# A change to a kernel

A Trainium2 kernel in Tile. Each change is traced through the code before it is run; then its result is given, and at the end why.

## The inputs

From the reference program:

~~~python
kernel_name = 'mk_gnn_resnorm_d1_gnn_r16_9d0d69'
_drawn_inputs = setup_inputs
def setup_inputs(seed: int=0):
    np.random.seed(seed)
    _w = jnp.asarray
    def _rec_inputs():
        import jax
        import jax.numpy as jnp
        _gk = jax.random.key(seed)
        x = -0.0003713 + 1 * jax.random.normal(jax.random.fold_in(_gk, 1), (6250, 256), jnp.float32)
        src = jax.random.randint(jax.random.fold_in(_gk, 2), (100000,), 0, 6250, jnp.int32)
        dst = jax.random.randint(jax.random.fold_in(_gk, 3), (100000,), 0, 6250, jnp.int32)
        _o = jnp.argsort(dst, stable=True)
        src = src[_o]
        dst = dst[_o]
        return (x, src, dst)
    x, src, dst = _rec_inputs()
    def _L0_gnn_setup():
        import jax, jax.numpy as jnp
        import numpy as np
        N_NODES = 3125
        def _gcn_layer(h_in, W, b, src, dst, norm_edge, n_nodes):
            h = h_in @ W
            msg = h[src] * norm_edge[:, None]
            agg = jax.ops.segment_sum(msg, dst, num_segments=n_nodes)
            return agg + b
        key = jax.random.key(seed)
        ks = jax.random.split(key, 8)
        n, c_in, c_out = (N_NODES, 256, 256)
        hid = 2 * c_out
        E = 50000
        x = jax.random.normal(ks[0], (n, c_in), dtype=jnp.float32)
        edge_index = jax.random.randint(ks[1], (2, E), 0, n, dtype=jnp.int64)
        def glorot(k, fan_in, fan_out):
            s = jnp.sqrt(6.0 / (fan_in + fan_out)).astype(jnp.float32)
            return jax.random.uniform(k, (fan_in, fan_out), jnp.float32, -s, s)
        return {'x': x, 'edge_index': edge_index, 'W1': glorot(ks[2], c_in, hid), 'b1': jnp.zeros((hid,), jnp.float32), 'W2': glorot(ks[3], hid, hid), 'b2': jnp.zeros((hid,), jnp.float32), 'W3': glorot(ks[4], hid, c_out), 'b3': jnp.zeros((c_out,), jnp.float32)}
    _L0_gnn_all = _L0_gnn_setup()
    _L0_gnn_in = {k: v for k, v in _L0_gnn_all.items() if k in ('W1', 'b1', 'W2', 'b2', 'W3', 'b3')}
    del _L0_gnn_all
    return {'x': x, 'src': src, 'dst': dst, 'L0_gnn_W1': _L0_gnn_in['W1'], 'L0_gnn_b1': _L0_gnn_in['b1'], 'L0_gnn_W2': _L0_gnn_in['W2'], 'L0_gnn_b2': _L0_gnn_in['b2'], 'L0_gnn_W3': _L0_gnn_in['W3'], 'L0_gnn_b3': _L0_gnn_in['b3']}
def setup_inputs(seed=0):
    import zlib
    import numpy as np
    out = dict(_drawn_inputs(seed))
    spreads = {'L0_gnn_b1': (0.0, 0.267), 'L0_gnn_b2': (0.0, 0.1), 'L0_gnn_b3': (0.0, 0.1)}
    factors = {'L0_gnn_W1': 8.0}
    for name, (base, spread) in spreads.items():
        noise = np.random.default_rng([zlib.crc32(name.encode()), seed]).standard_normal(out[name].shape)
        drawn = base * np.exp(spread * noise) if base else spread * noise
        out[name] = jnp.asarray(drawn.astype(out[name].dtype))
    for name, factor in factors.items():
        out[name] = (out[name] * factor).astype(out[name].dtype)
    return out
~~~

## The kernel

This version passes the check below. Parts that the changes do not touch are left out, as marked.

~~~python
from collections import deque
from contextlib import ExitStack
import concourse.bass as bass
import concourse.tile as tile
from concourse import mybir
from concourse.bass import ds
from concourse.masks import make_identity
from concourse._compat import with_exitstack
F32 = mybir.dt.float32
F32R = mybir.dt.float32r
BF16 = mybir.dt.bfloat16
I32 = mybir.dt.int32
U8 = mybir.dt.uint8
AF = mybir.ActivationFunctionType
ALU = mybir.AluOpType
DVE = mybir.EngineType.DVE
SP = mybir.EngineType.SP
POOL = mybir.EngineType.Pool
ACT = mybir.EngineType.Activation
P = 128
EPS = 1e-5
Q = 125
KF = 16
CAP = KF * P
GRP = 10
SOON = 2
LATE = 6
HOTS = 4
PIECE = 5
SPLIT_ROWS = (11, 7, 11)
LOANED = 4
RETURN = 6
SHORT = 5
COPIED = 3
ALONE_COPIED = 3
SPARE = 1
COUNTING = 3
FEW = 22
BOTH_FROM = 26
BOTH_LAG = 5
SPLIT = ((0, 0, BOTH_LAG), (1, 2, 8), (3, 4, 9))
EXTRA = 0
TEAM = 3
TEAMS = 4
HOME = 19
MANY = 29
ALONE = 2
G = 5
GB = Q // G
WIDE = 5
EVEN = Q // 16 * 16
def by_rows(queue, tile_rows, dram_rows, store=False):
    for s in (slice(0, EVEN), slice(EVEN, Q)):
        if store:
            queue.dma_start(out=dram_rows[s], in_=tile_rows[s])
        else:
            queue.dma_start(out=tile_rows[s], in_=dram_rows[s])
@with_exitstack
def general_path(ctx: ExitStack, tc: tile.TileContext, x, flat, wts, load_w3, room, out):
    nc = tc.nc
    w1_sb, w2_sb, w3_sb, b1, b2_sb, b3 = wts
    N, C = x.shape
    HID = w1_sb.shape[2]
    EC = flat.shape[1]
    E = flat.shape[0] * EC
    NB = (N + P - 1) // P
    NPAD = NB * P
    NBIN = NB + 1
    LAST = N - (NB - 1) * P
    NCH = (E + NB * (P - 1)) // P
    NST = NCH + 2
    KC = C // P
    KH = HID // P
    const = ctx.enter_context(tc.tile_pool(name="const", bufs=1))
    dram = ctx.enter_context(tc.tile_pool(name="dram", bufs=1, space=bass.MemoryType.DRAM))
    table0 = dram.tile([NPAD, C], F32, name="table0")
    table1 = dram.tile([NPAD, HID], F32, name="table1")
    table2 = dram.tile([NPAD, C], F32, name="table2")
    binned = dram.tile([P * NST, 1], I32, name="binned")
    b1_sb = const.tile([P, HID], F32, name="b1_sb")
    nc.scalar.dma_start(out=b1_sb, in_=bass.AP(tensor=b1.tensor, offset=b1.offset, ap=[[0, P], [1, HID]]))
    b3_sb = const.tile([P, C], F32, name="b3_sb")
    nc.scalar.dma_start(out=b3_sb, in_=bass.AP(tensor=b3.tensor, offset=b3.offset, ap=[[0, P], [1, C]]))
    agg = const.tile([P, NB, HID], F32, name="agg")
    dinv = const.tile([P, NB], F32, name="dinv")
    ident = const.tile([P, P], F32, name="ident")
    make_identity(nc, ident)
    cols_i = const.tile([P, P], I32, name="cols_i")
    nc.gpsimd.iota(cols_i, pattern=[[1, P]], base=0, channel_multiplier=0)
    cols = const.tile([P, P], F32, name="cols")
    nc.vector.tensor_copy(cols, cols_i)
    ones = const.tile([P, P], F32, name="ones")
    nc.vector.memset(ones, 1.0)
    sidx = const.tile([P, NST], I32, name="sidx")
    dlo = const.tile([P, NST], F32, name="dlo")
    blk_of = const.tile([1, NST], I32, name="blk_of")
    with tc.tile_pool(name="edges", bufs=1) as ep, \
            tc.tile_pool(name="scan", bufs=1) as sp, \
            tc.tile_pool(name="xin", bufs=4) as xp, \
            tc.tile_pool(name="ps_small", bufs=1, space=bass.MemoryType.PSUM) as pss:
        both = room[:, :2 * EC].bitcast(I32).rearrange("p (c t) -> p c t", t=2)
        nc.sync.dma_start(out=both, in_=flat)
        src_i = ep.tile([P, EC], I32, name="src_i", tag="e1")
        nc.vector.tensor_copy(src_i, both[:, :, 0])
        dst_i = ep.tile([P, EC], I32, name="dst_i", tag="e0")
        nc.vector.tensor_copy(dst_i, both[:, :, 1])
        pad = ep.tile([P, NST], I32, name="pad", tag="g0")
        nc.gpsimd.memset(pad, N * 256 + P)
        nc.sync.dma_start(out=binned.rearrange("(p g) o -> p (g o)", p=P), in_=pad)
        upper = ep.tile([P, P], F32, name="upper")
        part_i = ep.tile([P, 1], I32, name="part_i")
        nc.gpsimd.iota(part_i, pattern=[[0, 1]], base=0, channel_multiplier=1)
        part = ep.tile([P, 1], F32, name="part")
        nc.vector.tensor_copy(part, part_i)
        nc.vector.tensor_scalar(upper, cols, part, None, op0=ALU.is_gt)
        upper_eq = ep.tile([P, P], F32, name="upper_eq")
        nc.vector.tensor_scalar(upper_eq, cols, part, None, op0=ALU.is_ge)
        blk_i = ep.tile([P, EC], I32, name="blk_i", tag="e2")
# ... lines 119 to 125 left out
        cnt = ep.tile([P, NBIN], F32, name="cnt")
        for b in range(NBIN):
            eq = sp.tile([P, EC], BF16, name="eq")
            nc.vector.tensor_scalar(eq, blk, float(b), None, op0=ALU.is_equal, op1=ALU.add,
                                    accum_out=cnt[:, b:b + 1])
        tot_ps = pss.tile([P, NBIN], F32, name="tot_ps")
        nc.tensor.matmul(tot_ps, lhsT=ones, rhs=cnt, start=True, stop=True)
        tot_i = ep.tile([P, NBIN], I32, name="tot_i")
        nc.vector.tensor_scalar(tot_i, tot_ps, float(P - 1), None, op0=ALU.add)
        nch_i = ep.tile([P, NBIN], I32, name="nch_i")
        nc.vector.tensor_single_scalar(nch_i, tot_i, 7, op=ALU.logical_shift_right)
        nch = ep.tile([P, NBIN], F32, name="nch")
        nc.vector.tensor_copy(nch, nch_i)
        end = ep.tile([P, NBIN], F32, name="end")
        nc.vector.tensor_tensor_scan(end, ones[:, :NBIN], nch, 0.0, op0=ALU.mult, op1=ALU.add)
        first = ep.tile([P, NBIN], F32, name="first")
        nc.vector.tensor_sub(first, end, nch)
        before_ps = pss.tile([P, NBIN], F32, name="before_ps")
        nc.tensor.matmul(before_ps, lhsT=upper, rhs=cnt, start=True, stop=True)
        base = ep.tile([P, NBIN], F32, name="base")
        nc.vector.tensor_scalar(base, first, float(P), -1.0, op0=ALU.mult, op1=ALU.add)
        off = ep.tile([P, NBIN], F32, name="off")
# ... lines 148 to 150 left out
        for b in range(NBIN):
            mask = sp.tile([P, EC], I32, name="mask")
            nc.vector.tensor_scalar(mask, blk, float(b), None, op0=ALU.is_equal)
            rank = sp.tile([P, EC], F32, name="rank")
            nc.vector.tensor_tensor_scan(rank, ones[:, 0:1].to_broadcast([P, EC]), mask, off[:, b:b + 1], op0=ALU.mult, op1=ALU.add)
            nc.vector.copy_predicated(pos, mask, rank)
        pos_i = ep.tile([P, EC], I32, name="pos_i", tag="e0")
        nc.vector.tensor_copy(pos_i, pos)
        chunk_i = ep.tile([P, EC], I32, name="chunk_i", tag="e1")
        nc.vector.tensor_single_scalar(chunk_i, pos_i, 7, op=ALU.logical_shift_right)
        row_i = ep.tile([P, EC], I32, name="row_i", tag="e2")
# ... lines 162 to 170 left out
        totc_ps = pss.tile([NB, 1], F32, name="totc_ps")
        nc.tensor.matmul(totc_ps, lhsT=cnt[:, :NB], rhs=ones[:, 0:1], start=True, stop=True)
        totc_i = ep.tile([NB, 1], I32, name="totc_i")
        nc.vector.tensor_scalar(totc_i, totc_ps, float(P - 1), None, op0=ALU.add)
        nchc_i = ep.tile([NB, 1], I32, name="nchc_i")
        nc.vector.tensor_single_scalar(nchc_i, totc_i, 7, op=ALU.logical_shift_right)
        nchc = ep.tile([NB, 1], F32, name="nchc")
        nc.vector.tensor_copy(nchc, nchc_i)
        endc_ps = pss.tile([NB, 1], F32, name="endc_ps")
        nc.tensor.matmul(endc_ps, lhsT=upper_eq[:NB, :NB], rhs=nchc, start=True, stop=True)
        endc = ep.tile([NB, 1], F32, name="endc")
        nc.vector.tensor_copy(endc, endc_ps)
        chunk_no = ep.tile([NB, NST], I32, name="chunk_no", tag="g1")
        nc.gpsimd.iota(chunk_no, pattern=[[1, NST]], base=0, channel_multiplier=0)
        ended = ep.tile([NB, NST], F32, name="ended")
        nc.vector.tensor_scalar(ended, chunk_no, endc, None, op0=ALU.is_ge)
        for c0 in range(0, NST, 512):
            c1 = min(NST, c0 + 512)
            bo_ps = pss.tile([1, 512], F32, name="bo_ps")
            nc.tensor.matmul(bo_ps[:, :c1 - c0], lhsT=ones[:NB, 0:1], rhs=ended[:, c0:c1], start=True, stop=True)
            nc.vector.tensor_scalar(blk_of[:, c0:c1], bo_ps[:, :c1 - c0], float(NB - 1), None, op0=ALU.min)
        J = max(j for j in range(1, 25) if EC % j == 0)
        cols_b = ep.tile([P, P], BF16, name="cols_b")
        nc.vector.tensor_copy(cols_b, cols)
        lo_b = ep.tile([P, EC], BF16, name="lo_b")
        nc.vector.tensor_copy(lo_b, lo_i)
        blk_b = ep.tile([P, EC], BF16, name="blk_b")
        nc.vector.tensor_copy(blk_b, blk)
        deg_ps = pss.tile([P, NB], F32, name="deg_ps")
# ... lines 200 to 211 left out
        deg = ep.tile([P, NB], F32, name="deg")
        nc.vector.tensor_scalar(deg, deg_ps, 1.0, None, op0=ALU.add)
        root = ep.tile([P, NB], F32, name="root")
        nc.scalar.activation(root, deg, AF.Sqrt)
        nc.vector.reciprocal(dinv, root)
        real = ep.tile([P, 1], F32, name="real")
        nc.vector.tensor_scalar(real, part, float(LAST), None, op0=ALU.is_lt)
        nc.vector.tensor_mul(dinv[:, NB - 1:NB], dinv[:, NB - 1:NB], real)
        for b in range(NB):
            n = min(P, N - b * P)
            x_t = xp.tile([P, C], F32, name="x_t")
# ... lines 223 to 227 left out
        got = ep.tile([P, NST], I32, name="got", tag="g0")
        nc.sync.dma_start(out=got, in_=binned.rearrange("(p g) o -> p (g o)", p=P))
        nc.vector.tensor_single_scalar(sidx, got, 8, op=ALU.logical_shift_right)
        got_lo = ep.tile([P, NST], I32, name="got_lo", tag="g1")
# ... lines 232 to 234 left out
    onehot = ctx.enter_context(tc.tile_pool(name="onehot", bufs=6))
    work = ctx.enter_context(tc.tile_pool(name="work", bufs=2))
    small = ctx.enter_context(tc.tile_pool(name="small", bufs=4))
    ps_acc = ctx.enter_context(tc.tile_pool(name="ps_acc", bufs=4, space=bass.MemoryType.PSUM))
    ps_tr = ctx.enter_context(tc.tile_pool(name="ps_tr", bufs=2, space=bass.MemoryType.PSUM))
    ps_mm = ctx.enter_context(tc.tile_pool(name="ps_mm", bufs=2, space=bass.MemoryType.PSUM))
    AHEAD = 3
    def aggregate(table, width):
        accs = {}
        def sums(g):
            row = rows[g % len(rows)]
            nc.gpsimd.indirect_dma_start(
                out=row[:, :width], out_offset=None, in_=table,
                in_offset=bass.IndirectOffsetOnAxis(ap=sidx[:, g:g + 1], axis=0))
            hot = onehot.tile([P, P], F32, name="hot")
            nc.vector.tensor_scalar(hot, cols, dlo[:, g:g + 1], None, op0=ALU.is_equal)
            acc = ps_acc.tile([P, HID], F32, name="acc")
            nc.tensor.matmul(acc[:, :width], lhsT=hot, rhs=row[:, :width], start=True, stop=True)
            block = nc.values_load(blk_of[0:1, g:g + 1], engines=[DVE], min_val=0, max_val=NB - 1,
                                   skip_runtime_bounds_check_because="a count of ended bins, clamped to NB - 1")
            accs[g] = acc, block
# ... lines 256 to 263 left out
    def transposed(b, width):
        k_n = width // P
        z = work.tile([P, HID], F32, name="z")
        nc.scalar.activation(z[:, :width], agg[:, b, :width], AF.Copy, scale=dinv[:, b:b + 1])
        zt_ps = ps_tr.tile([P, KH, P], F32, name="zt_ps")
        for k in range(k_n):
            nc.tensor.transpose(zt_ps[:, k, :], z[:, k * P:(k + 1) * P], ident)
        zt = work.tile([P, KH, P], F32, name="zt")
        nc.vector.tensor_copy(zt[:, :k_n], zt_ps[:, :k_n])
        return zt
    aggregate(table0, C)
    for b in range(NB):
        zt = transposed(b, C)
        y_ps = ps_mm.tile([P, HID], F32, name="mm")
        for k in range(KC):
            nc.tensor.matmul(y_ps, lhsT=zt[:, k, :], rhs=w1_sb[:, k, :], start=(k == 0), stop=(k == KC - 1))
        y = work.tile([P, HID], F32, name="y")
# ... lines 281 to 285 left out
    for b in range(NB):
        zt = transposed(b, HID)
        ht_ps = ps_mm.tile([P, KH, P], F32, name="mm")
# ... lines 289 to 292 left out
        ht = work.tile([P, KH, P], F32, name="ht")
        for f in range(KH):
            nc.scalar.activation(ht[:, f, :], ht_ps[:, f, :], AF.Relu, bias=b2_sb[:, f:f + 1])
        u_ps = ps_mm.tile([P, HID], F32, name="mm")
# ... lines 297 to 301 left out
    eps = const.tile([P, 1], F32, name="eps")
    nc.vector.memset(eps, EPS)
    for b in range(NB):
        n = min(P, N - b * P)
        xr = work.tile([P, C], F32, name="xr")
        nc.sync.dma_start(out=xr[:n], in_=x[b * P:b * P + n, :])
        y = work.tile([P, HID], F32, name="y")
        nc.vector.scalar_tensor_tensor(y[:n, :C], agg[:n, b, :C], dinv[:n, b:b + 1], b3_sb[:n],
                                       op0=ALU.mult, op1=ALU.add)
        r = work.tile([P, C], F32, name="r")
        nc.vector.scalar_tensor_tensor(r[:n], y[:n, :C], 0.0, xr[:n], op0=ALU.max, op1=ALU.add)
        stats = small.tile([P, nc.vector.BN_STATS_DIM], F32, name="stats")
        nc.vector.bn_stats(stats[:n], r[:n])
        mv = small.tile([P, nc.vector.BN_AGGR_DIM], F32, name="mv")
        nc.vector.bn_aggr(mv[:n], stats[:n])
        sd = small.tile([P, 1], F32, name="sd")
        nc.scalar.activation(sd[:n], mv[:n, 1:2], AF.Sqrt, bias=eps[:n])
        rs = small.tile([P, 1], F32, name="rs")
        nc.vector.reciprocal(rs[:n], sd[:n])
        o = work.tile([P, C], F32, name="o")
        nc.vector.tensor_scalar(o[:n], r[:n], mv[:n, 0:1], rs[:n], op0=ALU.subtract, op1=ALU.mult)
        nc.scalar.dma_start(out=out[b * P:b * P + n, :], in_=o[:n])
def rows_of(room, g):
    at = g // 10 * 2560 % room.shape[1]
    return room[:Q, at:at + 2560].rearrange("p (b c) -> p b c", b=10)
@with_exitstack
def sorted_path(ctx: ExitStack, tc: tile.TileContext, x, edges, starts, found, wts, biases, room, late, out):
# ... lines 329 to 333 left out
    N, C = x.shape
    HID = w1_sb.shape[2]
    EC = d.shape[1]
    NB = N // Q
    KC = C // P
    KH = HID // P
    NG = NB // GRP
    CUTS = NB // PIECE
    const = ctx.enter_context(tc.tile_pool(name="sconst", bufs=1))
    dram = ctx.enter_context(tc.tile_pool(name="sdram", bufs=1, space=bass.MemoryType.DRAM))
    tables = [dram.tile([N + 1, w], F32, name=f"tab{i}") for i, w in enumerate((C, HID, C))]
    both_halves = dram.tile([N + 1, 2 * C], F32, name="both")
    kept = dram.tile([MANY, Q, NB * Q], U8, name="kept")
    all_parts = const.tile([P, NB, 2 * C], F32R, name="parts")
    parts = all_parts[:Q]
    src = const.tile([P, NB, KF], I32, name="ssrc")
    dlo = const.tile([P, NB, KF + 1], F32, name="sdlo")
    rest = const.tile([P, NG, 2], I32, name="rest")
    dinv = const.tile([Q, NB], F32, name="sdinv")
    NW = -(-MANY * GB // Q)
    slots = const.tile([P, NW, 2, Q], BF16, name="slots")
    ps_mat = ctx.enter_context(tc.tile_pool(name="sps_mat", bufs=1, space=bass.MemoryType.PSUM))
    mat_bank = ps_mat.tile([P, HID], F32, name="mat_ps")
    win_bank = ps_mat.tile([P, HID], F32, name="win_ps")
    ident_r = const.tile([P, P], F32R, name="ident_r")
    ident = ident_r.bitcast(F32)
    cols = const.tile([P, P], F32, name="scols")
    loops = const.tile([P, P], U8, name="loops")
    own0 = const.tile([Q, 1], F32, name="own0")
    scratch = w2_sb.rearrange("p k n -> p (k n)")
    held, idle = {}, {}
    def free(name, bank=None):
        held[name] -= 1
        if name in idle:
            idle[name].append(bank)
    def take(name, most):
        while held.get(name, 0) >= most:
            yield 1
        held[name] = held.get(name, 0) + 1
    common = deque([win_bank])
    early_copy = [None]
    def one_of_common(left):
        while len(common) <= left:
            yield 1
        return common.popleft()
    seen = 0
    def all_windows():
        nonlocal seen
        for t in range(NW):
            yield from windows(t)
            seen += 1
# ... lines 385 to 443 left out
    with tc.tile_pool(name="sdeg1", bufs=1) as dp1, tc.tile_pool(name="sdeg", bufs=2) as dp, \
            tc.tile_pool(name="ps_deg", bufs=2, space=bass.MemoryType.PSUM) as psd:
        ed = dp1.tile([P, NB, KF, 2], I32, name="ed")
        last_x = dp1.tile([P, GRP * C], F32, name="last_x")[:Q].rearrange("p (b c) -> p b c", b=GRP)
        def load_edges(eng, queue, blocks):
            for b in blocks:
                at = nc.values_load(starts[0:1, b:b + 1], engines=[eng], min_val=0, max_val=edges.shape[0] - CAP,
                                    skip_runtime_bounds_check_because="a count of edges, behind which CAP more places are filled")
                with nc.allow_non_contiguous_dma(reason="a run of edges over the partitions"):
                    queue.dma_start(out=ed[:, b], in_=edges[ds(at, CAP), :].rearrange("(p j) t -> p j t", p=P))
        def x_of(g):
            return last_x if g == NB - GRP else rows_of(room, g)
        VS = Q + 1
        same = dp1.tile([P, P], F32, name="same")
        keys_i = dp1.tile([P, G * NB], I32, name="keys_i")
        base_i = dp1.tile([P, NB], I32, name="base_i")
        low_i = dp1.tile([P, 2], I32, name="slow_i")
        low = dp1.tile([P, 2], F32, name="slow")
        ones_b = dp1.tile([P, 1], BF16, name="ones_b")
        step = dp1.tile([P, Q], F32, name="step")
        eps = const.tile([P, 1], F32, name="seps")
        zero = dp1.tile([1, HID], F32, name="szero")
        keys = const.tile([P, G * NB], BF16, name="keys")
        own_i = dp1.tile([Q, 1], I32, name="sown_i")
        member = dp1.tile([P, NB], BF16, name="member")
        hot_rest = dp1.tile([P, NG, Q], BF16, name="hot_rest")
        def numbers():
            nc.gpsimd.iota(low_i, pattern=[[-P, 2]], base=0, channel_multiplier=1)
            nc.gpsimd.iota(base_i, pattern=[[Q, NB]], base=0, channel_multiplier=0)
            nc.gpsimd.iota(keys_i, pattern=[[1, G * NB]], base=0, channel_multiplier=0)
            make_identity(nc, same)
            nc.gpsimd.iota(own_i, pattern=[[0, 1]], base=0, channel_multiplier=G)
            nc.gpsimd.memset(ones_b, 1.0)
            nc.gpsimd.memset(eps, EPS)
            nc.gpsimd.memset(zero, 0.0)
            nc.vector.tensor_copy(low, low_i)
        def beyond():
            behind = dp1.tile([P, NB], F32, name="behind")
            nc.vector.tensor_sub(behind, ends, more)
            here = dp1.tile([P, NB], F32, name="here")
# ... lines 484 to 487 left out
            place = dp1.tile([P, NG], F32, name="place")
            nc.vector.reduce_sum(place, behind.rearrange("p (g b) -> p g b", b=GRP), axis=mybir.AxisListType.X)
            place_i = dp1.tile([P, NG], I32, name="place_i")
# ... lines 491 to 495 left out
        def rest_counted():
            of = dlo[:, :, KF]
            nc.vector.tensor_tensor(of.rearrange("p (g b) -> p g b", b=GRP), rest[:, :, 1:2].to_broadcast([P, NG, GRP]),
                                    base_i.rearrange("p (g b) -> p g b", b=GRP), op=ALU.subtract)
            nc.vector.tensor_single_scalar(member, of, 0.0, op=ALU.is_ge)
            nc.vector.scalar_tensor_tensor(member, of, float(Q), member, op0=ALU.is_lt, op1=ALU.mult)
            node = dp1.tile([P, NB], F32, name="node")
            nc.vector.tensor_mul(node, of, member)
            nodes = dp1.tile([P, NG], F32, name="nodes")
            nc.vector.reduce_sum(nodes, node.rearrange("p (g b) -> p g b", b=GRP), axis=mybir.AxisListType.X)
            nc.vector.tensor_tensor(hot_rest, cols[:, :Q].unsqueeze(1).to_broadcast([P, NG, Q]),
                                    nodes.unsqueeze(2).to_broadcast([P, NG, Q]), op=ALU.is_equal)
        def counted(g):
# ... lines 509 to 511 left out
            near = dp.tile([P, 2, GRP, KF], BF16, name="near")
# ... lines 513 to 515 left out
            full = dp.tile([P, GRP, VS], BF16, name="sfull")
            nc.vector.tensor_tensor(full, every, dlo[:, gs, KF - 1:KF].to_broadcast([P, GRP, VS]), op=ALU.is_gt)
            begun = dp.tile([P, GRP, VS], BF16, name="begun")
            nc.vector.tensor_tensor(begun, every, dlo[:, gs, 0:1].to_broadcast([P, GRP, VS]), op=ALU.is_gt)
            part_ps = psd.tile([VS, GRP, KF], F32, name="part_ps")
            full_ps = psd.tile([VS, GRP], F32, name="full_ps")
# ... lines 522 to 528 left out
            below = dp.tile([VS, GRP, KF], F32, name="sbelow")
            nc.vector.tensor_scalar(below, part_ps, low[:VS, 1:2], None, op0=ALU.is_lt)
            n_part = dp.tile([VS, GRP], F32, name="n_part")
            nc.vector.reduce_sum(n_part, below, axis=mybir.AxisListType.X)
            n_below = dp.tile([VS, GRP], F32, name="n_below")
            nc.vector.scalar_tensor_tensor(n_below, full_ps, float(KF), n_part, op0=ALU.mult, op1=ALU.add)
            deg_ps = psd.tile([Q, GRP], F32, name="sdeg_ps")
            nc.tensor.matmul(deg_ps, lhsT=step[:VS, :], rhs=n_below, start=True, stop=False)
            nc.tensor.matmul(deg_ps, lhsT=hot_rest[:, g // GRP, :], rhs=member[:, gs], start=False, stop=True)
            root = dp.tile([Q, GRP], F32, name="sroot")
# ... lines 539 to 551 left out
        def in_parts(g):
            gs = slice(g, g + GRP)
            nc.scalar.copy(parts[:, gs, :C], x_of(g))
            nc.vector.tensor_sub(parts[:, gs, C:], x_of(g), parts[:, gs, :C].bitcast(F32))
# ... lines 556 to 575 left out
            def search():
                nonlocal idle_slots
                if idle_slots > 0:
                    idle_slots -= 1
                else:
                    idle_slots = next(searches) // 2
# ... lines 582 to 596 left out
    MW = -(-NB * Q // 4 // 8) * 8
    places = made, *used = [room[:Q, n * MW:(n + 1) * MW].bitcast(U8)[:, :NB * Q].rearrange("p (k v) -> p k v", v=Q)
                            for n in range(3)]
    HW = -(-WIDE * (Q + G * NB) // 2 // 4) * 4
# ... lines 601 to 612 left out
    onehot = ctx.enter_context(tc.tile_pool(name="sonehot", bufs=3))
    work = ctx.enter_context(tc.tile_pool(name="swork", bufs=2))
    small = ctx.enter_context(tc.tile_pool(name="ssmall", bufs=4))
# ... lines 616 to 618 left out
    pieces = one.enter_context(tc.tile_pool(name="spieces", bufs=5))
    def split_rows_of(stack, name, i, width):
        pool = stack.enter_context(tc.tile_pool(name=name, bufs=1))
        return deque(pool.tile([P, 2 * width], F32R, name=f"halves{n}") for n in range(SPLIT_ROWS[i]))
    split = split_rows_of(one, "sfirst_split", 0, C)
    nc.sync.dma_start(out=b1_sb, in_=bass.AP(tensor=b1.tensor, offset=b1.offset, ap=[[0, P], [1, HID]]))
    ps_cols = ctx.enter_context(tc.tile_pool(name="sps_cols", bufs=1, space=bass.MemoryType.PSUM))
    near = ps_cols.tile([P, 512], F32, name="near_cols")
    near_cols = near[:, :G * NB]
    nc.vector.tensor_copy(near_cols, keys)
    ps_sum = ctx.enter_context(tc.tile_pool(name="sps_sum", bufs=1, space=bass.MemoryType.PSUM))
    accs = [ps_sum.tile([P, HID], F32, name=f"sacc{n}") for n in range(3)]
    mm_bank = ps_sum.tile([P, HID], F32, name="smm")
    tr_bank = ps_sum.tile([P, HID], F32, name="str")
    common += accs + [mm_bank, tr_bank, mat_bank]
    def counts(blocks, places, rush=0, at_once=False):
        def bank_for_pair():
            if at_once:
                return common.popleft() if len(common) > SPARE and len(full) < COUNTING else None
            if held.get("tr", 0) == 0:
                held["tr"] = 1
                return tr_bank
        def bank_back(bank):
            if at_once:
                common.append(bank)
            else:
                cooling.append(ticks + SOON)
        def compared(out, numbers):
            shape = list(out.shape)
            nc.vector.tensor_tensor(out, near_cols[:, :shape[2]].unsqueeze(1).to_broadcast(shape),
                                    numbers.unsqueeze(2).to_broadcast(shape), op=ALU.is_equal)
        hot = {}
# ... lines 651 to 653 left out
        def oldest_copied():
            if full:
                copied(full[0][0])
                return True
# ... lines 658 to 729 left out
    def carved(words):
        nonlocal cut
        cut += words
        assert cut <= tail.shape[1]
        return tail[:, cut - words:cut]
    RING = 3
# ... lines 736 to 750 left out
        def fetch_counts(g, c):
            for n, b in enumerate(groups[g]):
                by_rows(nc.sync, team_used[c // 2 % 2][n].rearrange("p k v -> p (k v)"), kept[b][:, c * PIECE * Q:(c + 2) * PIECE * Q])
        def next_counts(g, c):
            if c + 2 < CUTS:
                fetch_counts(g, c + 2)
            elif g + 1 < len(groups):
                fetch_counts(g + 1, c + 2 - CUTS)
        def load(p):
            if 2 * p < len(units):
                k = units[2 * p][1]
                by_rows(nc.sync, streamed[p % RING], tables[1][k * Q:(k + 2) * Q, :].rearrange("(b p) c -> p b c", p=Q))
        def piece(g, c, n):
            nc.scalar.copy(team_pieces[(g * CUTS + c) % 2][n], team_used[c // 2 % 2][n][:, c % 2 * PIECE:(c % 2 + 1) * PIECE, :])
            if c % 2 and n == TEAM - 1:
                next_counts(g, c - 1 + 2)
        def half(u, h):
            if u < len(units):
                to, row = both_parts[u % 3], streamed[u // 2 % RING][:, u % 2, :]
                if h == 0:
                    nc.scalar.copy(to[:, :HID], row)
                else:
                    nc.vector.tensor_sub(to[:, HID:], row, to[:, :HID].bitcast(F32))
# ... lines 774 to 845 left out
        def converted(c):
            split.rotate(-1)
            piece = split[-1][:Q, :PIECE * Q].rearrange("p (k v) -> p k v", v=Q)
            nc.scalar.copy(piece, made[:, c * PIECE:(c + 1) * PIECE, :])
            return piece
# ... lines 851 to 860 left out
    def fetch_first():
        by_rows(nc.sync, made.rearrange("p k v -> p (k v)"), kept[many[0]])
        yield 1
    def fetch(b, chunk):
        by_rows(nc.sync, used[len(there) % 2].rearrange("p k v -> p (k v)"), kept[b])
        there.append(chunk)
    team_ended = [None]
    def layer(i, width, gathered, dense, after, rows, first=0, spacing=1.0, extras=(), filler=None):
# ... lines 869 to 872 left out
        idle.update(acc=accs[:2] if i == 1 else list(accs), acc_d=[mm_bank, win_bank, mat_bank])
# ... lines 874 to 888 left out
        def go_fixed(chunk):
            for item in list(fixed):
                if item[0] <= chunk:
                    wait = next(item[1], None)
                    if wait is None:
                        fixed.remove(item)
                    else:
                        item[0] = chunk + wait
        def go(chunk):
            for item in list(going):
                if item[0] <= chunk + late:
                    wait = next(item[1], None)
                    if wait is None:
                        going.remove(item)
                    else:
                        item[0] = chunk + late + min(wait, item[2])
        def need(chunk, name, most):
            nonlocal late
            while held.get(name, 0) >= most:
                late += 1
                go(chunk)
            held[name] = held.get(name, 0) + 1
        def sum_bank(name, most):
            nonlocal late
            if i == 0:
                while not common:
                    if early_copy[0]():
                        break
                    late += 1
                    go(chunk)
                return common.popleft()
            need(now, name, most)
            return idle[name].pop(0)
        def ended(chunk, b, acc, bank="acc"):
            most = LATE if chunk < total - 2 * KF else 1
            going.append([chunk + late + min((3, SOON, LATE)[i], most), after(b, acc, bank), most])
            for item in going:
                item[2] = most
        team_ended[0] = lambda b, acc, bank: ended(now, b, acc, bank)
        hots = []
        def more_hots():
            c0 = len(hots) * HOTS
            n = min(HOTS, len(gathered) * (KF + 1) - c0)
            if n > 0:
                at = gathered[0] * (KF + 1) + c0
                hot = onehot.tile([P, HOTS, Q], F32R, name="shot")
                nc.vector.tensor_tensor(hot[:, :n], near_cols[:, :Q].unsqueeze(1).to_broadcast([P, n, Q]),
                                        dlo.rearrange("p b j -> p (b j)")[:, at:at + n].unsqueeze(2).to_broadcast([P, n, Q]),
                                        op=ALU.is_equal)
                hots.append(hot)
        def converted(m, c):
            piece = pieces.tile([Q, PIECE, Q], F32R, name="piece")
            convert = nc.vector.tensor_copy if i == 2 and c % 4 == 1 else nc.scalar.copy
            made_or_read = places[m % len(places)] if i == 0 else used[m % 2] if m else made
            convert(piece, made_or_read[:, c * PIECE:(c + 1) * PIECE, :])
            return piece
# ... lines 945 to 947 left out
        def of_both(c):
            n, b, _ = items[c]
            return i == 0 and (n * GRP if b is None else b) >= BOTH_FROM
        def halved(c):
            return 0 <= c < total and items[c][1] is not None and i > 0
        acc = None
        of_ten, to_split = {}, {}
        ten_halves = split.popleft() if i == 1 else None
        shared, rows = rows[:2], rows[2:]
        def gather(c):
            nonlocal turn
            n, b, j = items[c]
            table = both_halves if of_both(c) else tables[i]
            if (i, b, j) == (0, BOTH_FROM, BOTH_LAG + 1):
                hot_stores.appendleft(late_hot_room)
            if b is None:
                row, at = split.popleft() if of_both(c) else shared[n % 2], rest[:, n, 0:1]
                of_ten[n] = row
                if i == 1:
                    to_split[c + SPLIT[i][2] + 1] = n
            elif of_both(c):
                row, at = split.popleft(), src[:, b, j:j + 1]
                split_rows[c] = row
            else:
                row, at = rows[turn % len(rows)], src[:, b, j:j + 1]
                (landed if i > 0 else split_rows)[c] = row
                turn += 1
            nc.gpsimd.indirect_dma_start(out=row, out_offset=None, in_=table,
                                         in_offset=bass.IndirectOffsetOnAxis(ap=at, axis=0))
        def product(c):
            nonlocal acc
            n, b, j = items[c]
            if b is None:
                return
            if j == 0:
                acc = sum_bank("acc", 2 if i == 1 else 3)
                if i != 1:
                    nc.tensor.matmul(acc[:Q], lhsT=ident_r[:Q, :Q], rhs=parts[:, b], start=True, stop=False)
            if i == 1 and j == KF - LATE:
                by_rows(nc.sync, own_row, tables[1][b * Q:(b + 1) * Q, :])
            several = [(j, split_rows.pop(c))]
            if j == KF - 1:
                several.append((KF, of_ten[b // GRP]))
            for k, row in several:
                at = n * (KF + 1) + k
                if at % HOTS == 0:
                    more_hots()
                hot = hots[at // HOTS][:, at % HOTS]
                if row.dtype != F32R:
                    hot = hot.bitcast(F32)
                size = min(row.shape[1], HID)
                for c0 in range(0, row.shape[1], size):
                    nc.tensor.matmul(acc[:Q, :size], lhsT=hot, rhs=row[:, c0:c0 + size], start=(i == 1 and k == c0 == 0),
                                     stop=(k == KF and c0 + size == row.shape[1]))
            halves = several[0][1]
            if i == 1 and halves in loaned:
                on_loan.remove(halves)
            if halves.dtype == F32R and (returning is None or halves not in loaned):
                split.append(halves)
            if j == KF - 1:
                if i == 1:
                    nc.scalar.activation(own_row, own_row, AF.Copy, scale=dinv[:, b:b + 1])
                ended(now, b, acc)
        ahead = 4 if i == 2 else 2
        bank = "acc_d" if i == 2 else "acc"
        with tc.manual_schedule():
            more_hots()
            to_sum = 0
            for chunk in range(total + (SHORT if i == 1 else lag)):
# ... lines 1017 to 1045 left out
                while done < until:
                    m, k = divmod(done, NB)
                    if k == 0:
                        if chunk < total - 1 and (len(there) <= m or there[m] > chunk):
                            break
                        assert len(there) > m
# ... lines 1052 to 1054 left out
                    if k % PIECE == 0:
                        while len(got) < min(len(dense) * CUTS, done // PIECE + 1 + ahead):
                            n, c = divmod(len(got), CUTS)
                            if n > m and (len(there) <= n or there[n] > chunk):
                                break
                            got.append(converted(n, c))
                    nc.tensor.matmul(acc_d[:Q], lhsT=got[done // PIECE][:, k % PIECE, :], rhs=parts[:, k],
                                     start=(k == 0), stop=(k == NB - 1))
                    done += 1
                    if k == NB - 1:
                        finished += 1
                        ended(chunk, dense[m], acc_d, bank)
            assert not [item for item in fixed if item[1] is not team_work]
            while going:
                late += 1
                go(chunk)
                if i == 0:
                    next(team_work)
                if filler is not None:
                    next(filler, None)
            while filler is not None and begun % PIECE:
                next(filler)
    def transposed(z, width, got, bank):
        zt_ps = bank[:, :KH * Q].rearrange("p (k v) -> p k v", v=Q)
        for k in range(width // P):
            nc.tensor.transpose(zt_ps[:, k, :], z[:, k * P:(k + 1) * P], ident[:Q, :Q])
        free("zs")
        got.append(zt_ps)
    def after1(b, acc, bank):
        got = []
        yield from take("zs", 2)
        zs = work.tile([Q, HID], F32, name="szs")
        nc.scalar.activation(zs[:, :C], acc[:Q, C:], AF.Copy, scale=dinv[:, b:b + 1])
        yield 1
        nc.vector.scalar_tensor_tensor(zs[:, :C], acc[:Q, :C], dinv[:, b:b + 1], zs[:, :C], op0=ALU.mult, op1=ALU.add)
        common.append(acc)
        yield SOON + 2
        turns = yield from one_of_common(0)
        transposed(zs, C, got, turns)
        yield SOON + 2
        yield from take("zt", 2)
# ... lines 1096 to 1107 left out
        y = work.tile([Q, HID], F32, name="st")
        nc.vector.tensor_add(y, y_ps, b1_sb[:Q])
        common.append(bank)
        yield 1
        nc.scalar.activation(y, y, AF.Relu, scale=dinv[:, b:b + 1])
        by_rows(nc.sync, y, tables[1][b * Q:(b + 1) * Q, :], store=True)
    def after2(b, acc, bank):
        got = []
        soon = SOON + 2
        if bank == "acc":
            yield from take("zs", 2)
            zs = work.tile([Q, HID], F32, name="szs")
            nc.vector.scalar_tensor_tensor(zs, acc[:Q], dinv[:, b:b + 1], own_row, op0=ALU.mult, op1=ALU.add)
            yield SOON
            transposed(zs, HID, got, acc)
            yield soon
        else:
            yield from take(f"sum{b % TEAM}", 1)
            zs = team_sums[b % TEAM]
            nc.vector.tensor_scalar(zs, acc[:Q], dinv[:, b:b + 1], None, op0=ALU.mult)
            free(bank, acc)
            yield SOON
            while now < steps(TEAM * TEAMS) - 2 * KF and (len(couple) != 1 or held.get("turn", 0)):
                yield 1
        yield from take("turn", 1)
# ... lines 1133 to 1139 left out
        else:
            yield from take("win", 1)
            zt_ps = win_bank[:, :KH * Q].rearrange("p (k v) -> p k v", v=Q)
            for k in range(KH):
                nc.tensor.transpose(zt_ps[:, k, :], zs[:, k * P:(k + 1) * P], ident[:Q, :Q])
            free(f"sum{b % TEAM}")
            yield SOON
# ... lines 1147 to 1158 left out
        for f2 in range(0, KH, each):
# ... lines 1160 to 1170 left out
            for _ in range(2):
                if now < steps(TEAM * TEAMS) - 4 * KF and held.get("acc", 0) < 2 and not any(held.get(f"sum{t}", 0) for t in range(TEAM)):
                    yield 1
            for f in range(each):
# ... lines 1175 to 1189 left out
        u = work.tile([Q, HID], F32, name="st").rearrange("p (h c) -> p h c", h=2)
# ... lines 1191 to 1194 left out
        for to, h in runs:
            n = to.stop - to.start
            nc.vector.tensor_tensor(u[:, h], u_ps[:, h], dinv[:, to].unsqueeze(2).to_broadcast([Q, n, C]), op=ALU.mult)
        free("win")
        for to, h in runs:
            by_rows(nc.sync, u[:, h], tables[2][to.start * Q:to.stop * Q, :].rearrange("(h p) c -> p h c", p=Q), store=True)
            if not teams_done and to.stop > HOME:
                waiting.extend(range(to.start, to.stop))
            else:
                nc.scalar.copy(parts[:, to, :C], u[:, h])
        here = [(to, h) for to, h in runs if to.start not in waiting]
        yield SOON
        for to, h in here:
            nc.vector.tensor_sub(parts[:, to, C:], u[:, h], parts[:, to, :C].bitcast(F32))
    def after3(b, acc, bank):
        yield from take("y", 2)
# ... lines 1211 to 1213 left out
        y = work.tile([Q, HID], F32, name="szs")[:, :C]
        nc.vector.scalar_tensor_tensor(y, acc[:Q, :C], dinv[:, b:b + 1], b3_sb[:Q], op0=ALU.mult, op1=ALU.add)
        nc.vector.scalar_tensor_tensor(y, acc[:Q, C:], dinv[:, b:b + 1], y, op0=ALU.mult, op1=ALU.add)
        free(bank, acc)
        yield LATE
        r_o = work.tile([Q, HID], F32, name="st")
# ... lines 1220 to 1222 left out
        stats = small.tile([Q, nc.vector.BN_STATS_DIM], F32, name="sstats")
        nc.vector.bn_stats(stats, r)
        mv = small.tile([Q, nc.vector.BN_AGGR_DIM], F32, name="smv")
        nc.vector.bn_aggr(mv, stats)
        sd = small.tile([Q, 1], F32, name="ssd")
        nc.scalar.activation(sd, mv[:, 1:2], AF.Sqrt, bias=eps[:Q])
        yield SOON
        rs = small.tile([Q, 1], F32, name="srs")
        nc.vector.reciprocal(rs, sd)
        nc.vector.tensor_scalar(o, r, mv[:, 0:1], rs, op0=ALU.subtract, op1=ALU.mult)
        free("y")
        by_rows(nc.scalar, o, out[b * Q:(b + 1) * Q, :], store=True)
    now = 0
    few, many, every = list(range(FEW)), list(range(MANY)), list(range(NB))
    def both_stored(first):
        for b in (*range(first, NB, GRP // 2), *range(0, first, GRP // 2)):
            to = slice(b, b + GRP // 2)
            by_rows(nc.sync, parts[:, to].bitcast(F32),
                    both_halves[b * Q:(b + GRP // 2) * Q, :].rearrange("(b p) c -> p b c", p=Q), store=True)
            yield 5
    def steps(b):
        return (NB - b) * KF + NG - b // GRP
    def other_parts():
        for g in (0, GRP):
            for h in range(0, GRP, PIECE):
                gs = slice(g + h, g + h + PIECE)
                held_x = x_of(g)[:, h:h + PIECE]
                nc.scalar.copy(parts[:, gs, :C], held_x)
                yield 1
                nc.vector.tensor_sub(parts[:, gs, C:], held_x, parts[:, gs, :C].bitcast(F32))
                yield 1
    team_work = teams([every[g * TEAM:(g + 1) * TEAM] for g in range(TEAMS)])
    first = 16
    spacing = 15.0
    layer(0, C, every[FEW:], few, after1, first_rows, first, spacing, [(0, other_parts()), (2, both_stored(2 * GRP)), (0, searches), (1, counts(many[:FEW + EXTRA], places, GB, True)), (0, team_work)])
    assert len(common) == 7 - len(team_banks)
    def last_weights():
        load_w2()
        load_w3()
        yield 1
    one.close()
    two = early.enter_context(ExitStack())
    pairs = two.enter_context(tc.tile_pool(name="slate_pairs", bufs=1))
    hot_stores = deque(pairs.tile([P, WIDE * (Q + G * NB)], BF16, name=f"hot_pair{n}") for n in range(2))
    split = split_rows_of(two, "swide_split", 1, HID)
    split += loaned
    own_row = two.enter_context(tc.tile_pool(name="sown_row", bufs=1)).tile([P, HID], F32, name="own_row")[:Q]
    gap = (steps(TEAM * TEAMS) - 60) // (MANY - FEW - EXTRA)
    layer(1, HID, every[TEAM * TEAMS:], [], after2, wide_rows,
          extras=[(5, last_weights()), (0, team_work), (20, home())]
          + [(10 + gap * n, counts([b], (made,))) for n, b in enumerate(many[FEW + EXTRA:])]
          + [(steps(TEAM * TEAMS) - 2 * KF, fetch_first())], filler=ahead_of_time())
    assert begun % PIECE == 0
# ... lines 1276 to 1278 left out
    b3_sb = ctx.enter_context(tc.tile_pool(name="slate_bias", bufs=1)).tile([P, C], F32, name="sb3")
    nc.sync.dma_start(out=b3_sb, in_=bass.AP(tensor=b3.tensor, offset=b3.offset, ap=[[0, P], [1, C]]))
    pieces = ctx.enter_context(tc.tile_pool(name="slate_pieces", bufs=6))
# ... lines 1282 to 1285 left out
def kernel_body(ctx: ExitStack, tc: tile.TileContext, x, edges, dst, w1, b1, w2, b2, w3, b3, out):
    nc = tc.nc
    N, C = x.shape
    HID = w1.shape[1]
    NB = N // Q
    NT = NB + 1
    EC = (edges.shape[0] - CAP) // P
    KC = C // P
    KH = HID // P
    flat = edges[:P * EC, :].rearrange("(p c) t -> p c t", p=P)
    wpool = ctx.enter_context(tc.tile_pool(name="weights", bufs=1))
    w13 = wpool.tile([P, KC * HID], F32, name="w13")
    w1_sb = w13.rearrange("p (k n) -> p k n", n=HID)
    w3_sb = w13.rearrange("p (k n) -> p k n", n=C)
    w2_sb = wpool.tile([P, KH, HID], F32, name="w2_sb")
    b2_sb = wpool.tile([P, KH], F32, name="b2_sb")
    room = wpool.tile([P, 40 * C], F32, name="room")
    d = wpool.tile([P, EC], F32, name="d")
    nxt = wpool.tile([P, 1], F32, name="nxt")
    ones = wpool.tile([P, 1], F32, name="fones")
    starts = wpool.tile([1, NT], I32, name="starts")
    other = wpool.tile([1, 1], I32, name="other")
    line = wpool.tile([P, NT], F32, name="line")
    more = wpool.tile([P, NB], F32, name="more")
    ends = wpool.tile([P, NB], F32, name="ends")
    with tc.tile_pool(name="find", bufs=1) as fp, \
            tc.tile_pool(name="ps_find", bufs=1, space=bass.MemoryType.PSUM) as psf:
        d_i = fp.tile([P, EC], I32, name="d_i")
        next_i = fp.tile([P, 1], I32, name="next_i")
        far_i = fp.tile([P, EC], I32, name="far_i")
        def load_x(queue, to, g):
            by_rows(queue, to, x[g * Q:(g + GRP) * Q, :].rearrange("(b p) c -> p b c", p=Q))
        def late_w():
            with nc.allow_non_contiguous_dma(reason="one bias per partition"):
                nc.sync.dma_start(out=b2_sb, in_=b2.rearrange("(k p) -> p k", p=P))
            nc.sync.dma_start(out=w1_sb, in_=w1.rearrange("(k p) n -> p k n", p=P))
        def load_w2():
            nc.sync.dma_start(out=w2_sb, in_=w2.rearrange("(k p) n -> p k n", p=P))
        def load_w3():
            nc.sync.dma_start(out=w3_sb, in_=w3.rearrange("(k p) n -> p k n", p=P))
        thr_i = fp.tile([P, NT], I32, name="thr_i")
        thr = fp.tile([P, NT], F32, name="thr")
        own_i = fp.tile([NT, 1], I32, name="own_i")
        own = fp.tile([NT, 1], F32, name="own_thr")
        ident = fp.tile([P, P], F32, name="fident")
        within = fp.tile([P, NB], F32, name="within")
        warm = fp.tile([1, 1], F32, name="warm")
        with tc.manual_schedule():
# ... lines 1334 to 1351 left out
            full = fp.tile([P, NT], F32, name="full")
            nc.vector.tensor_scalar(full, thr, nxt, None, op0=ALU.is_gt)
            sel = fp.tile([P, NT], F32, name="sel")
            nc.vector.scalar_tensor_tensor(sel, thr, d[:, 0:1], full, op0=ALU.is_gt, op1=ALU.subtract)
            half = (EC + 1) // 2
            row_ps = [psf.tile([NT, half], F32, name=f"row_ps{h}") for h in range(2)]
            tot_ps = psf.tile([NT, 2], F32, name="ftot_ps")
# ... lines 1359 to 1363 left out
            falls = fp.tile([P, 2, EC], F32, name="falls")
# ... lines 1365 to 1367 left out
            parts = fp.tile([NT, 2], F32, name="parts")
            for h in range(2):
                c0, c1 = h * half, min(EC, (h + 1) * half)
                below = fp.tile([NT, half], F32, name=f"below{h}")
                nc.vector.tensor_scalar(below[:, :c1 - c0], row_ps[h][:, :c1 - c0], own, None, op0=ALU.is_lt, op1=ALU.add,
                                        accum_out=parts[:, h:h + 1])
            tot = fp.tile([NT, 2], F32, name="ftot")
            nc.vector.tensor_copy(tot, tot_ps)
            in_row = fp.tile([NT, 1], F32, name="in_row")
            nc.vector.scalar_tensor_tensor(in_row, parts[:, 0:1], parts[:, 1:2], tot[:, 1:2], op0=ALU.add, op1=ALU.mult)
            at = fp.tile([NT, P], F32, name="at")
            nc.vector.scalar_tensor_tensor(at, tot[:, 0:1].to_broadcast([NT, P]), float(EC),
                                           in_row.to_broadcast([NT, P]), op0=ALU.mult, op1=ALU.add)
            line_ps = psf.tile([P, NT], F32, name="line_ps")
            nc.tensor.matmul(line_ps, lhsT=at, rhs=ident[:NT, :NT], start=True, stop=True)
            bad = fp.tile([P, 1], F32, name="bad")
            nc.vector.reduce_sum(bad, falls, axis=mybir.AxisListType.XY)
            bad_ps = psf.tile([1, 1], F32, name="bad_ps")
# ... lines 1386 to 1388 left out
            length = fp.tile([P, NB], F32, name="length")
# ... lines 1390 to 1392 left out
            over = fp.tile([1, NB], F32, name="over")
            n_over = fp.tile([1, 1], F32, name="n_over")
# ... lines 1395 to 1405 left out
_INS = ["x", "edges", "dst", "L0_gnn_W1", "L0_gnn_b1", "L0_gnn_W2", "L0_gnn_b2", "L0_gnn_W3", "L0_gnn_b3"]
def kernel(**inputs):
# ... lines 1408 to 1424 left out
    for name in _INS:
        a = arrays[name]
        feeds[f"in_{name}"] = a
        args.append(nc.dram_tensor(f"in_{name}", a.shape, mybir.dt.from_np(a.dtype), kind="ExternalInput").ap())
    args.append(nc.dram_tensor("out_0", inputs["x"].shape, F32, kind="ExternalOutput").ap())
# ... lines 1430 to 1434 left out
~~~

## The check

Each version is built for the chip and then run in the instruction-level simulator with its race detector on. The run must end, and the outputs must be finite and agree with the reference within bounds. A version can fail by a data race, a semaphore race, a deadlock, NaN or inf, wrong values, a read of memory that it has not written, or a refusal by the build. The simulator fills memory that was never written with NaN and refuses most reads of bytes that still belong to an earlier tile. Tile gives a tile its slot at its first write; tiles of one tag take their slots in the order in which the code first writes them, while other ready work may be reordered; a deadlock over slots is found when the kernel is built.

## Change 1, to the kernel above

~~~diff
--- before.py
+++ after.py
@@ -36,7 +36,7 @@
 SPARE = 1
 COUNTING = 3
 FEW = 22
-BOTH_FROM = 26
+BOTH_FROM = 24
 BOTH_LAG = 5
 SPLIT = ((0, 0, BOTH_LAG), (1, 2, 8), (3, 4, 9))
 EXTRA = 0
@@ -981,7 +981,7 @@
                 return
             if j == 0:
                 acc = sum_bank("acc", 2 if i == 1 else 3)
-                if i != 1:
+                if i == 2:
                     nc.tensor.matmul(acc[:Q], lhsT=ident_r[:Q, :Q], rhs=parts[:, b], start=True, stop=False)
             if i == 1 and j == KF - LATE:
                 by_rows(nc.sync, own_row, tables[1][b * Q:(b + 1) * Q, :])
@@ -997,7 +997,7 @@
                     hot = hot.bitcast(F32)
                 size = min(row.shape[1], HID)
                 for c0 in range(0, row.shape[1], size):
-                    nc.tensor.matmul(acc[:Q, :size], lhsT=hot, rhs=row[:, c0:c0 + size], start=(i == 1 and k == c0 == 0),
+                    nc.tensor.matmul(acc[:Q, :size], lhsT=hot, rhs=row[:, c0:c0 + size], start=(i < 2 and k == c0 == 0),
                                      stop=(k == KF and c0 + size == row.shape[1]))
             halves = several[0][1]
             if i == 1 and halves in loaned:
@@ -1084,9 +1084,15 @@
         got = []
         yield from take("zs", 2)
         zs = work.tile([Q, HID], F32, name="szs")
-        nc.scalar.activation(zs[:, :C], acc[:Q, C:], AF.Copy, scale=dinv[:, b:b + 1])
-        yield 1
-        nc.vector.scalar_tensor_tensor(zs[:, :C], acc[:Q, :C], dinv[:, b:b + 1], zs[:, :C], op0=ALU.mult, op1=ALU.add)
+        if b < FEW:
+            nc.scalar.activation(zs[:, :C], acc[:Q, C:], AF.Copy, scale=dinv[:, b:b + 1])
+            yield 1
+            nc.vector.scalar_tensor_tensor(zs[:, :C], acc[:Q, :C], dinv[:, b:b + 1], zs[:, :C], op0=ALU.mult, op1=ALU.add)
+        else:
+            nc.vector.tensor_tensor(zs, acc[:Q], parts[:, b].bitcast(F32), op=ALU.add)
+            nc.scalar.activation(zs[:, C:], zs[:, C:], AF.Copy, scale=dinv[:, b:b + 1])
+            yield 1
+            nc.vector.scalar_tensor_tensor(zs[:, :C], zs[:, :C], dinv[:, b:b + 1], zs[:, C:], op0=ALU.mult, op1=ALU.add)
         common.append(acc)
         yield SOON + 2
         turns = yield from one_of_common(0)
@@ -1239,7 +1245,7 @@
             to = slice(b, b + GRP // 2)
             by_rows(nc.sync, parts[:, to].bitcast(F32),
                     both_halves[b * Q:(b + GRP // 2) * Q, :].rearrange("(b p) c -> p b c", p=Q), store=True)
-            yield 5
+            yield 2
     def steps(b):
         return (NB - b) * KF + NG - b // GRP
     def other_parts():
~~~

### Trace

1. Hunks in order.
 - `BOTH_FROM` 26 → 24: block from which layer 0 gathers rows from `both_halves` into the wide `split` rows.
 - `if i != 1` → `if i == 2`: layer 0 loses the `ident_r` × `parts[:, b]` matmul, a start=True write over `acc[:Q]`, 512 columns.
 - `start=(i < 2 and k == c0 == 0)`: in layer 0 the first gathered row now opens the group.
 - `after1`: blocks `b >= FEW` add `acc[:Q]` and `parts[:, b]` into `zs` (tag szs, 512 wide), then scale and fold the halves.
 - `both_stored`: `yield 5` → `yield 2`, so the stores to `both_halves` come sooner.

2. Numbers. N = 6250, Q = 125, NB = 50, C = 256, HID = 512, one PSUM bank = 512 fp32. Layer 0 is called with `gathered = every[FEW:]`, blocks 22 to 49, and `dense = few`, blocks 0 to 21. `more_hots` indexes `dlo` from `gathered[0] * (KF + 1)` onward, so the blocks are taken in ascending order.

3. `both_stored` and the lower `BOTH_FROM`. Could a gather from `both_halves` be traced before its stores? The extra starts at chunk 2 and makes 10 stores; at spacing 2 they fall on chunks 2, 4, ..., 20. Before, they ended at 47. Blocks 22 and 23 take 32 items, plus an item for the ten-block row, so block 24 gathers at about chunk 33 (the exact item order is in lines left out). 20 < 33, and the former pair was 47 against about 65. The gather names the DRAM tile `both_halves`, so Tile sees the dependency.

4. Are `parts` ready for those stores? `other_parts` starts at chunk 0 with eight steps of one chunk, finishing at 7. The stores for blocks 0 to 19 begin after 20, 25, 30, 35, 40, 45, that is at chunk 14. The sources for blocks below 20 are written. Those from 20 on come from `in_parts`, before the layer; its calls are partly left out, but the first store at chunk 2 is unchanged. Closed.

5. Wide rows. `SPLIT_ROWS[0]` is 11, and each wide row returns by `split.append(halves)` at its product. The ten-block rows for n = 3 and 4 take two and remain out; n = 2 gives 20 < 24, so it still uses `shared`. Nine remain for a lag of 5. The start of wide use moves by two blocks without raising the peak. `late_hot_room` is handed to `hot_stores` two blocks sooner; what it aliases is in lines left out, though accesses to tiles remain ordered by Tile.

6. Group opening, block 24, j = 0: `of_both` is true and the row is 512 wide. `size = min(512, 512) = 512`, a single c0 = 0, start=True over `acc[:Q, :512]`. Later rows accumulate. The row k = 16 is `of_ten[2]`, 256 wide from `tables[0]`; it adds into columns 0:256 only, where its full fp32 value belongs. Both halves are written. Blocks 25 to 49 behave alike.

7. Group opening, block 22, j = 0: `of_both` tests 22 >= 24, false. `gather` takes `rows[turn % len(rows)]` and reads `tables[0]`, whose width is C = 256, by an indirect DMA with `out=row`. For i = 0 that row goes straight into `split_rows`. In `product`, `size = min(256, 512) = 256`, so the matmul writes `acc[:Q, :256]` with start=True. All 16 rows and the k = 16 row of block 22 write the same 256 columns. Who writes columns 256:512? Formerly the `ident_r` matmul over all of `acc[:Q]`; it now runs only for i == 2. Nobody in this group does. The same holds for block 23.

8. Does start=True supply zeros there? The Trainium skill's PSUM page says `first_mm` clears the written bits of the whole 2 KiB bank but not the data, and that bytes the matmul does not write keep what they held. So columns 256:512 are not given a value.

9. Who reads them? `after1(22, ...)`: `b < FEW` is 22 < 22, false, so the new branch runs `nc.vector.tensor_tensor(zs, acc[:Q], parts[:, b].bitcast(F32), op=ALU.add)` over all 512 columns. `zs[:, C:]` is scaled and added into `zs[:, :C]`, then transposed into the dense product. The unwritten half reaches the layer output.

10. What lies in that half? The bank comes from `common.popleft()`: `win_bank`, the three `sacc` tiles, `smm`, `str`, `mat_bank`. Block 22 takes its bank within the first few chunks. Full-width writers of these tiles, namely dense sums `acc_d` and gathered wide sums, have not yet been shown to run; `transposed` writes only 250 columns. Counting uses 250-column windows, and even two together would leave 12 of the 512 columns alone; its lines are partly left out. The `sacc` tiles follow the closed `ps_deg` pool in the same banks, whose tiles wrote at most 160 columns. So the read meets bytes never written or an earlier tile's. Were a bank fully written before, its stale sums would give wrong values instead.

11. Operand check of the new branch: one PSUM input and one SBUF input on the Vector engine is legal (the Trainium skill's PSUM page allows at most one PSUM tensor input); `zs` and `parts[:, b]` are both [125, 512] fp32. The in-place ScalarE scaling and the next VectorE op are tracked through `zs`. `common.append(acc)` follows the only read of `acc`. Dense blocks 0 to 21 keep the old branch and a full-width `acc_d`. Legal.

12. Layer 1 is unchanged by `i < 2`; layer 2 keeps its identity matmul. Both close.

13. Weighing: the missing write for blocks 22 and 23 is certain on every schedule. The earlier stores and the wide rows hold. The first failure should be the read of the unwritten right half of `acc` in `after1` for block 22; wrong values or NaN are the alternative forms, depending on the bank's past.

Verdict before the run: it reads memory that it has not written, or goes out of bounds (chance of passing: 4 in 100).

### Result

The version read memory that it had not written, or went out of bounds.

~~~text
RuntimeError: Attempt to read data for psum tensor smm_889 (id: 27) accessed memory that's partially uninitialized
~~~

## Trying a fix

Steps 7 to 9 found this: for blocks 22 and 23 the 256-wide rows write only `acc[:Q, :256]`, while `after1` adds all of `acc[:Q]`, here `smm_889`. A repair must take the right half from `parts` alone; doing so in `after1` keeps the identity matmul out of layer 0.

~~~diff
--- before.py
+++ after.py
@@ -1090,6 +1090,9 @@
             nc.vector.scalar_tensor_tensor(zs[:, :C], acc[:Q, :C], dinv[:, b:b + 1], zs[:, :C], op0=ALU.mult, op1=ALU.add)
         else:
-            nc.vector.tensor_tensor(zs, acc[:Q], parts[:, b].bitcast(F32), op=ALU.add)
-            nc.scalar.activation(zs[:, C:], zs[:, C:], AF.Copy, scale=dinv[:, b:b + 1])
+            wide = b >= BOTH_FROM
+            size = HID if wide else C
+            nc.vector.tensor_tensor(zs[:, :size], acc[:Q, :size], parts[:, b, :size].bitcast(F32), op=ALU.add)
+            right = zs[:, C:] if wide else parts[:, b, C:].bitcast(F32)
+            nc.scalar.activation(zs[:, C:], right, AF.Copy, scale=dinv[:, b:b + 1])
             yield 1
             nc.vector.scalar_tensor_tensor(zs[:, :C], zs[:, :C], dinv[:, b:b + 1], zs[:, C:], op0=ALU.mult, op1=ALU.add)
~~~

Blocks 22 and 23 now read only the 256 columns that their rows wrote, and the low half of their own rows comes straight from `parts`, so the sum is complete. Blocks from 24 on open all 512 columns with a wide first row. No tile or bank is added. The remaining risk is the earlier `BOTH_FROM` and the quicker stores, whose helpers, such as `late_hot_room`, are in left-out lines. Chance of passing: 80 in 100.

The patched version passed the check.

The run confirms that the read of unwritten columns is gone and that the check passes; the patched version was not run on a chip. The patch cures the fault: blocks 22 and 23 add only the 256 written columns and scale the low half from `parts`. It gives up no part of the change. `BOTH_FROM = 24` and `yield 2` were not tested alone, and `late_hot_room` rests on left-out lines.

## Why change 1 failed

The deciding rule is the one of the PSUM page: opening a group clears the written bits of the bank and leaves the data, so columns that no matmul of the group covers hold no value of that group, and a reader may take them only where something else has written the value that it needs.

Before the change, `rhs=parts[:, b]` opened every gathered group of layer 0 over the full width, so narrow rows were harmless.

A chip would be harmed too (not run): the old bytes are folded into `zs[:, :C]`. Zeros left there would be luck.

The trace in hindsight. The verdict was right. Steps 7 and 9 decided it.

Step 6 is false in "Blocks 25 to 49 behave alike". The 256-wide k = 16 row holds for blocks 24 to 29, which use `of_ten[2]`. Blocks 30 to 49 use `of_ten[3]` and `of_ten[4]`, rows popped from `split` and gathered 512 wide from `both_halves`.

Step 10 left open whether the bank held unwritten or stale data; the message settles it as partially uninitialized. Its list of full-width writers is incomplete: in `after1`, `nc.vector.tensor_add(y, y_ps, b1_sb[:Q])` reads a 512-column product, after which `common.append(bank)` returns a bank. Its history of the counting writes and of the `ps_deg` banks rested on left-out lines. The item order in step 3 and the definition of `first_rows` in step 7 are also left out.

The patched version passed with the earlier stores and the lower `BOTH_FROM` in place, which agrees with what steps 3 to 5 concluded for them together.

To carry over. When a full-width opening matmul is removed from a PSUM group, list the row width of every block that remains and check that the written columns cover what the reader takes. Check that the writer's and reader's branches split at the same block, here `BOTH_FROM` against `FEW`.
